# A change to a kernel

A Trainium2 kernel in raw Bass. Each change is traced through the code before it is run; then its result is given, and at the end why.

## The inputs

From the reference program:

~~~python
kernel_name = 'mk_gnn_preln_d1_gnn_r16_673c24'
~~~

The reference program's inputs, by name, type and shape:

~~~text
x: float32 [1024, 512]
src: int32 [16384]
dst: int32 [16384]
L0_gnn_cond: float32 [16, 256, 512]
L0_gnn_bn_w: float32 [512]
L0_gnn_bn_b: float32 [512]
L0_gnn_gcn_in_w: float32 [512, 512]
L0_gnn_gcn_in_b: float32 [512]
L0_gnn_gcn_out_w: float32 [512, 512]
L0_gnn_gcn_out_b: float32 [512]
L0_gnn_Wq: float32 [4, 512, 512]
L0_gnn_Wk: float32 [4, 512, 512]
L0_gnn_Wv: float32 [4, 512, 512]
L0_gnn_Wo: float32 [4, 512, 512]
L0_gnn_ln2_w: float32 [4, 512]
L0_gnn_ln2_b: float32 [4, 512]
L0_gnn_ln3_w: float32 [4, 512]
L0_gnn_ln3_b: float32 [4, 512]
L0_gnn_geglu_w: float32 [4, 512, 4096]
L0_gnn_geglu_b: float32 [4, 4096]
L0_gnn_ffo_w: float32 [4, 2048, 512]
L0_gnn_ffo_b: float32 [4, 512]
~~~

## The kernel

This version passes the check below. Parts that the changes do not touch are left out, as marked.

~~~python
import concourse.bass as bass
from concourse import mybir
from contextlib import ExitStack
def gnn_preln_kernel(
    nc: bass.Bass,
    x: bass.AP,
    src: bass.AP,
    dst: bass.AP,
    condT: bass.AP,
    pieces: bass.AP,
    cols: bass.AP,
    rows: bass.AP,
    out: bass.AP,
):
# ... lines 15 to 24 left out
    NT, KC = N // P, D // P
    GROUPS = condT.shape[0]
    M = condT.shape[3] // 2
    PAIRS = 4
# ... lines 29 to 32 left out
    UNITS = GROUPS * PAIRS
    MG = 8
    PIECES = 4 * MG
# ... lines 36 to 41 stand in the diff
    SET_PIECES = [DOWN_PIECE[q] + 1 + c for q in range(MG - 1) for c in range(2)]
    FIRST_ORDER = (0, 1, 2, 3, 8, 9, 4, 5, 6, 7)
    COL = {"bn_w": 0, "bn_b": 4, "ln2_w": 8, "ln2_b": 24, "ln3_w": 40, "ln3_b": 56, "geglu_b": 72}
# ... lines 45 to 50 left out
    G_FIRST, G_STEP = 15, 14
# ... lines 52 to 60 left out
    with ExitStack() as ctx:
        def sb(name, shape, dt, where=ctx):
            return where.enter_context(nc.sbuf_tensor(name, shape, dt))
        def sem(name):
            return ctx.enter_context(nc.semaphore(name))
        stage = sb("stage", [P, 2, 1024], f32)
        o_full = sb("o_full", [P, PAIRS, P], f32)
# ... lines 68 to 110 left out
        (oT_hi, oT_lo), (sums_s,) = overlay(
            [("oT_hi", [P, PAIRS, P], f32r), ("oT_lo", [P, PAIRS, P], f32r)],
            [("sums_s", [P, 4, 256], f32)])
        (h,), (oh_s, oh_d, iota0, iota1, shift, minus, before, ones16, ind, ge, per_col, need_row), (_, raw0) = overlay(
            [("h", [P, NT, D], f32)],
            [("oh_s", [P, RING, P], f16), ("oh_d", [P, RING, HALF], f16), ("iota0", [P, SLOTS + 1], f16),
             ("iota1", [P, HALF], f16), ("shift", [P, HALF], f16), ("minus", [P, P], f16),
             ("before", [P, P], f16), ("ones16", [P, P], f16), ("ind", [P, NT, P], f16),
             ("ge", [P, SLOTS], f16), ("per_col", [P, NT], f16), ("need_row", [P, P], f16)],
# ... lines 120 to 204 left out
        ps = ctx.enter_context(nc.psum_tensor("ps", [P, 8, 512], f32))
# ... lines 206 to 241 left out
        w_hi_ok, w_ok = sem("w_hi_ok"), sem("w_ok")
# ... lines 243 to 252 left out
        o_hi_ok, o_ok, wo_mm, h_att, z3_ok, h_bias = (sem("o_hi_ok"), sem("o_ok"), sem("wo_mm"),
                                                      sem("h_att"), sem("z3_ok"), sem("h_bias"))
        t3_mm, full3_ok, x3_hi_ok, x3_ok = sem("t3_mm"), sem("full3_ok"), sem("x3_hi_ok"), sem("x3_ok")
        u_mm, gel_ok, ff_ok, f_hi_ok, f_ok, ffo_mm, h_ffo = (
            sem("u_mm"), sem("gel_ok"), sem("ff_ok"), sem("f_hi_ok"), sem("f_ok"), sem("ffo_mm"),
            sem("h_ffo"))
# ... lines 259 to 265 stand in the diff
            eng.sem_inc(waited, 1)
        def bits(ap):
            return ap.bitcast(f32)
# ... lines 269 to 277 left out
        def set_piece(q, c):
            return DOWN_PIECE[q - 1] + 1 + c
        def set_place(part, c):
            return (wg_hi, wg_lo)[part][:, 1 - c].rearrange("p k v n -> p (k v n)")[:, 0:7 * 256]\
                .rearrange("p (b n) -> p b n", n=256)
# ... lines 283 to 292 stand in the diff
                    4: (xT3_hi, xT3_lo)[part][1][:, 0:2, :]}[n]
        def x_block(n, tiles):
            row, col = {11: (0, 0), 12: (0, 1), 21: (1, 0), 22: (1, 1)}[n]
            return z3[:, 4 * col + tiles.start:4 * col + tiles.stop, 256 * row:256 * row + 256]
# ... lines 297 to 299 left out
            return t_place(part, n)[:, :, tiles.start * P:tiles.stop * P].rearrange("p k (t n) -> p t k n", n=P)
        def t_whole(n, tiles):
            return t_sum(n, tiles).rearrange("p t (k n) -> p t k n", n=P)
# ... lines 303 to 309 stand in the diff
            sp.dma_start(ends_i[:, 1, :], dst).then_inc(ends_in, 16)
            for half in range(2):
                r = slice(half * NT // 2, (half + 1) * NT // 2)
# ... lines 313 to 315 left out
            def piece(n, slot, first=False):
                if not first:
                    sp.wait_ge(w_ok, n - 1)
                sp.dma_start(stage[:, slot, :], pieces[FIRST_ORDER[n]]).then_inc(stage_in[slot], 16)
# ... lines 320 to 331 left out
            for n in range(7, FIRST_PIECES):
                piece(n, n % 2)
            sp.wait_ge(w_ok, FIRST_PIECES)
            def load_raw(g):
                sp.dma_start(stage[:, :, :].rearrange("p a n -> p (a n)"),
# ... lines 337 to 341 left out
            with sp.Fori(0, L) as l:
# ... lines 343 to 346 left out
                def load_piece(r, at):
                    sp.wait_ge(w_ok, FIRST_PIECES + PIECES * l + r - 1)
                    sp.dma_start(stage[:, r % 2, :], pieces[FIRST_PIECES + PIECES * l + at])                      .then_inc(stage_in[r % 2], 16)
# ... lines 350 to 353 left out
                def load_set(q, c):
                    r = set_piece(q, c)
                    place = stage[:, r % 2, :].rearrange("p (b k n) -> p b k n", b=4, k=2)
                    sp.wait_ge(w_ok, FIRST_PIECES + PIECES * l + r - 1)
                    for v in range(2):
                        part = pieces[bass.ds(FIRST_PIECES + PIECES * l + 4 * q - 1, 2)]                            .rearrange("r p (k v n) -> p r k v n", k=2, v=2)[:, :, :, v, c * P:(c + 1) * P]
                        for row in range(2):
                            sp.dma_start(place[:, (1 + row, 3 * row)[v]], part[:, row]).then_inc(set_in[c], 16)
# ... lines 362 to 372 left out
                sp.wait_ge(w_ok, FIRST_PIECES + PIECES * l + DOWN_PIECE[MG - 1] + 1)
# ... lines 374 to 377 left out
                sp.wait_ge(w_ok, FIRST_PIECES + PIECES * l + PIECES)
# ... lines 379 to 381 left out
            sp.wait_ge(w_ok, FIRST_PIECES + PIECES * L)
# ... lines 383 to 393 left out
        def _(pool):
            pool.sem_inc(f_ok, 2)
            pool.sem_inc(x3_ok, 2)
# ... lines 397 to 415 left out
            def rsqrt(k):
                wait_apart(pool, ln, 2 * k + 2)
                pool.tensor_scalar(veps[:, :], mv[:, 1:2], EPS, None, ALU.add).then_inc(rs, 1)
                pool.wait_ge(rs, 2 * k + 1)
                pool.tensor_tensor(rstd[:, :], veps[:, :], mhalf[:, 0:1], ALU.pow).then_inc(rs, 1)
            def w_low(n, slot, hi, lo):
                pool.wait_ge(w_hi_ok, n + 1)
                pool.tensor_tensor(lo, stage[:, slot, :], bits(hi), ALU.subtract).then_inc(w_ok, 1)
            pool.wait_ge(d5_ok, 1)
            pool.wait_ge(iota_ok, 1)
            pool.tensor_tensor(d_low[:, :, :], d5[:, 0, :].unsqueeze(2).broadcast_to([P, CHUNKS, 32]),
                               iota0[:, 0:32].unsqueeze(1).broadcast_to([P, CHUNKS, 32]),
                               ALU.subtract).then_inc(d_low_ok, 1)
            for half in range(2):
                part = slice(half * NT // 2, (half + 1) * NT // 2)
                pool.wait_ge(x_ln, NT * half + NT)
                pool.tensor_scalar(x_veps[:, part], x_mv[:, part, 1], EPS, None, ALU.add).then_inc(x_rs, 1)
# ... lines 433 to 435 left out
                pool.tensor_tensor(x_nm[:, part], x_mv[:, part, 0], x_rstd[:, part], ALU.mult).then_inc(x_rs, 1)
                pool.wait_ge(x_rs, 4 * half + 3)
                pool.tensor_scalar(x_nm[:, part], x_nm[:, part], -1.0, None, ALU.mult).then_inc(x_rs, 1)
# ... lines 439 to 441 left out
            pool.tensor_scalar(x_veps[:, 0:KC], x_mv[:, 0:KC, 1], EPS, None, ALU.add).then_inc(b_rs, 1)
# ... lines 443 to 446 left out
            def zero_q():
                pool.memset(bits(qbd_hi[:, :, :, :]), 0.0).then_inc(qb_zero, 1)
                pool.memset(bits(qbd_lo[:, :, :, :]), 0.0).then_inc(qb_zero, 1)
# ... lines 450 to 457 left out
            with pool.Fori(0, L) as l:
                norm0 = 2 * NT * l
                def x2_low(g):
                    pool.wait_ge(x2_hi_ok, GROUPS * l + g + 1)
                    pool.tensor_tensor(xT2_lo[:, :, :].rearrange("p k n -> p (k n)"), full[:, 0, :],
                                       bits(xT2_hi[:, :, :].rearrange("p k n -> p (k n)")),
                                       ALU.subtract).then_inc(x2_ok, 1)
# ... lines 465 to 470 left out
                def x3_low(t):
                    r = slice(t % 4 * P, (t % 4 + 1) * P)
                    pool.wait_ge(x3_hi_ok, NT * l + t + 1)
                    for ks in (slice(0, 2), slice(2, KC)):
                        last = pool.tensor_tensor(xT3_lo[t // 4][:, ks, r],
                                                  z3[:, t, :].rearrange("p (k n) -> p k n", n=P)[:, ks, :],
                                                  bits(xT3_hi[t // 4][:, ks, r]), ALU.subtract)
                    last.then_inc(x3_ok, 1)
                def f_low(q, s, half, c):
                    pool.wait_ge(f_hi_ok, 32 * l + 4 * q + s + 1)
                    pool.tensor_tensor(f_lo[q % 2][:, c, half * HALF:(half + 1) * HALF], ff[:, s % 2, :],
                                       bits(f_hi[q % 2][:, c, half * HALF:(half + 1) * HALF]),
                                       ALU.subtract).then_inc(f_ok, 1)
                def down_low(q):
                    r = DOWN_PIECE[q]
                    w_low(FIRST_PIECES + PIECES * l + r, r % 2, down_place(0, q), down_place(1, q))
                def ahead_low(m):
                    r = AHEAD_PIECE[m]
                    w_low(FIRST_PIECES + PIECES * l + r, r % 2, attn_place(0, m // 2, m % 2), attn_place(1, m // 2, m % 2))
# ... lines 490 to 517 stand in the diff
                    f_low(q, 3, 0, 1)
                    if q + 1 < MG:
                        set_low(q + 1, 1)
# ... lines 521 to 523 left out
                wait_apart(pool, f_ok, 2 + 32 * l + 32)
# ... lines 525 to 530 left out
        def _(act):
            def w_high(n, slot, place):
                wait_apart(act, stage_in[slot], 8 * n + (16 if slot == 0 else 8))
                act.activation(place, stage[:, slot, :], ACT.Copy).then_inc(w_hi_ok, 1)
            def cond_high(n, slot, part, raw):
                act.activation(cond_hi[slot][:, 2 * part:2 * part + 2, :].rearrange("p k n -> p (k n)"), raw[:, part, :],
                               ACT.Copy).then_inc(c_hi, 1)
            act.wait_ge(col_mm, 1)
            act.activation(per_col[:, :], ps[:, 0, 0:NT], ACT.Copy).then_inc(col_ok, 1)
            act.activation(deg[:, :], ps[:, 0, 0:NT], ACT.Copy).then_inc(col_ok, 1)
# ... lines 541 to 546 left out
            act.activation(need[0:NT, :], ps[0:NT, 1, 0:1], ACT.Copy, scale=1.0 / P, bias=(P - 1) / 2 / P)\
                .then_inc(need_ok, 1)
            act.wait_ge(need_ok, 1)
            act.activation(need[0:NT, :], need[0:NT, :], ACT.Copy, bias=ROUND).then_inc(need_ok, 1)
# ... lines 551 to 560 left out
            def z1_of(t):
                act.wait_ge(x_rs, 4)
                act.activation(z1[:, t, :], x1[:, t, :], ACT.Identity, scale=x_rstd[:, t:t + 1],
                               bias=x_nm[:, t:t + 1]).then_inc(x0_ok, 1)
# ... lines 565 to 569 left out
            def y_high(k):
                act.wait_ge(bn_ok, 3)
                act.activation(yT_hi[:, k, :], x0T[:, k, :], ACT.Identity, scale=bn[:, k:k + 1],
                               bias=bn[:, KC + k:KC + k + 1]).then_inc(y_hi, 1)
            def y_by_scalar(k):
                act.activation(y_place(k), x0T[:, k, :], ACT.Identity, scale=bn[:, k:k + 1],
                               bias=bn[:, KC + k:KC + k + 1]).then_inc(y_far, 1)
            def xs_high(use, t):
                act.wait_ge(xs_ok, NT * use + t + 1)
                act.activation(xs_hi[:, t, :], xs_of(use, t), ACT.Copy).then_inc(xs_hi_ok, 1)
# ... lines 580 to 584 left out
            def sign(c):
                if c >= RING:
                    act.wait_ge(oh_used, c - RING + 1)
                act.activation(oh_d[:, c % RING, 0:SLOTS + 1], iota0[:, :], ACT.Sign, scale=-1.0,
                               bias=chunk[:, c:c + 1])\
# ... lines 590 to 610 left out
            for t in range(NT):
                first = G_FIRST + 1 + G_STEP * t
# ... lines 613 to 668 left out
            with act.Fori(0, L) as l:
                def raw_here(n):
                    wait_apart(act, raw_in, 16 * GROUPS * l + 16 * n + 16)
                def v_high(u, mc, slot, bank=V_BANK):
                    act.wait_ge(v_mm, u + 1)
                    act.activation(v_hi[:, slot, mc, :], ps[:, bank, :], ACT.Copy).then_inc(v_hi_ok, 1)
                def k_high(u):
                    act.wait_ge(k_mm, u + 1)
                    act.activation(kT_hi[:, :], ps[:, K_BANK, :], ACT.Copy).then_inc(k_hi_ok, 1)
# ... lines 678 to 681 left out
                def q_copy(g):
                    act.wait_ge(q_mm, g + 1)
                    act.activation(q_sb[:, :], ps[:, Y_BANK, :], ACT.Copy, scale=Q_SCALE).then_inc(q_ok, 1)
# ... lines 685 to 692 left out
                def o_high(g):
                    act.wait_ge(o_part_ok, 2 + PAIRS * g + PAIRS)
                    act.activation(oT_hi[:, :, :], o_full[:, :, :], ACT.Copy).then_inc(o_hi_ok, 1)
                def x3_high(t):
                    wait_apart(act, t3_mm, NT * l + t + 1)
                    for k in range(KC):
                        last = act.activation(z3[:, t, k * P:(k + 1) * P],
                                              ps[:, T3_BANK[t], k * P:(k + 1) * P], ACT.Identity,
                                              scale=cols_sb[:, bass.ds(COL["ln3_w"] + KC * l + k, 1)],
                                              bias=cols_sb[:, bass.ds(COL["ln3_b"] + KC * l + k, 1)])
# ... lines 703 to 707 left out
                def piece_high(r, place):
                    wait_apart(act, stage_in[r % 2], 16 * (FIRST_PIECES // 2 + LOADS * l + loads(r)))
                    act.activation(place, stage[:, r % 2, :], ACT.Copy).then_inc(w_hi_ok, 1)
                def up_high(r):
                    piece_high(r, up_place(0, 0, r))
                def unit(u, g, p, par, last=False, first=False, opens_last=False):
# ... lines 714 to 717 left out
                    for b in range(2):
                        e = act.activation(pe_[:, b, :], ps[:, S_BANK, b * M:(b + 1) * M], ACT.Exp,
                                           bias=nmx[:, b:b + 1], accum_out=rsum[:, b:b + 1])
# ... lines 721 to 731 left out
                    if p == 0 and not first:
# ... lines 733 to 740 left out
                    act.activation(pT[:, :, 0, :], ps[:, T_BANK, :].rearrange("p (c n) -> p c n", n=P),
                                   ACT.Copy)\
# ... lines 743 to 753 left out
                def body(g, par, last=False, ahead=True):
                    u, gg = UNITS * l + PAIRS * g, GROUPS * l + g
                    for p in range(1, 4):
                        unit(u + p, gg, p, par, last)
                        if ahead and p == 2:
                            raw_here(g + 2)
                            cond_high(g + 2, par, 0, stage)
                        if ahead and p == 3:
# ... lines 762 to 774 stand in the diff
                q_high(GROUPS * l)
                unit(UNITS * l, GROUPS * l, 0, 0, first=True)
# ... lines 777 to 780 left out
                body(GROUPS - 1, 1, last=True, ahead=False)
                o_high(GROUPS * l + GROUPS - 1)
# ... lines 783 to 789 stand in the diff
                    r = DOWN_PIECE[q]
                    piece_high(r, down_place(0, q))
                def ahead_high(m):
                    r = AHEAD_PIECE[m]
                    piece_high(r, attn_place(0, m // 2, m % 2))
# ... lines 795 to 809 stand in the diff
                        act.wait_ge(wo_mm, GROUPS * l + GROUPS)
                    act.wait_ge(t_ok, 8 * l + 4 * part + {1: 1, 3: 2, 2: 3}[n])
# ... lines 812 to 818 stand in the diff
                    if q == 1 and s == 0:
                        act.wait_ge(t_lo_ok, 7 * l + 7)
# ... lines 821 to 865 stand in the diff
                    if q + 1 < MG:
                        sums_high(q + 1, 0)
                    f_high(q, 2, 1, 1)
                    set_gelu(q, 1, 1)
                    f_high(q, 3, 0, 1)
# ... lines 871 to 879 stand in the diff
                for m in range(5, 8):
                    ahead_high(m)
            act.wait_ge(w_ok, FIRST_PIECES + PIECES * L)
            act.wait_ge(c_lo, 2 * GROUPS * L + 2)
            for t in range(NT):
                act.wait_ge(hT_mm, t + 1)
                act.activation(yT_hi[:, :, t * P:(t + 1) * P],
                               ps[:, t, :].rearrange("p (k n) -> p k n", n=P), ACT.Copy).then_inc(y_hi, 1)
            act.wait_ge(at_in, 16)
            for t in range(NT):
                act.activation(at_hi[:, t, :], at16b[:, t, :], ACT.Copy, bias=FLUSHES * MID_LOW)\
# ... lines 891 to 896 left out
            for t in range(NT):
                act.wait_ge(res_in[t // (NT // 2)], 16)
                act.activation(z_end(t), x_end(t), ACT.Identity, scale=x_rstd[:, t:t + 1], bias=x_nm[:, t:t + 1])\
                    .then_inc(x_end_ok, 1)
        @block.vector
        def _(dve):
# ... lines 903 to 931 left out
            dve.tensor_scalar(pay_half[:, :, 1], ends_i[:, 1, :], 1.0, -0.5, ALU.add, ALU.mult).then_inc(pay_ok, 1)
            dve.tensor_scalar(pay_half[:, :, 0], low_i[:, :], -0.5, None, ALU.mult).then_inc(pay_ok, 1)
            dve.tensor_scalar(lane_of, iota1[:, 0:P], P + 0.5, None, ALU.subtract).then_inc(pay_ok, 1)
# ... lines 935 to 956 left out
            dve.tensor_reduce(pos, pos_in.rearrange("p b c -> p c b"), AX.X, ALU.add).then_inc(pos_ok, 1)
            dve.wait_ge(pos_ok, 2)
            dve.tensor_scalar(chunk_up, pos, 1.0 / P, ROUND, ALU.mult, ALU.add).then_inc(pos_ok, 1)
            dve.wait_ge(pos_ok, 3)
            dve.tensor_scalar(chunk[:, :], chunk_up, ROUND, 0.5, ALU.subtract, ALU.add).then_inc(pos_ok, 1)
            dve.wait_ge(pos_ok, 4)
            dve.scalar_tensor_tensor(lane[:, :], chunk[:, :], -float(P), pos, ALU.mult, ALU.add).then_inc(pos_ok, 1)
# ... lines 964 to 997 left out
            def cond_low(n, slot, part, raw):
                wait_apart(dve, c_hi, 2 * n + part + 1)
                place = slice(2 * part, 2 * part + 2)
                dve.tensor_tensor(cond_lo[slot][:, place, :].rearrange("p k n -> p (k n)"), raw[:, part, :],
                                  bits(cond_hi[slot][:, place, :].rearrange("p k n -> p (k n)")), ALU.subtract)\
                    .then_inc(c_lo, 1)
# ... lines 1004 to 1226 left out
            with dve.Fori(0, L) as l:
# ... lines 1228 to 1315 left out
                def residual(g, k):
                    dve.wait_ge(wo_mm, GROUPS * l + g + 1)
                    dve.tensor_tensor(h[:, g, :], h[:, g, :], ps[:, Y_BANK, :], ALU.add).then_inc(h_att, 1)
                    wait_apart(dve, h_att, GROUPS * l + g + 2)
                    norm_stats(k, [h[:, g, :]])
                def z3_of(g, k):
                    norm_wait(k)
                    dve.tensor_scalar(z3[:, g, :], h[:, g, :], mv[:, 0:1], rstd[:, 0:1],
                                      ALU.subtract, ALU.mult).then_inc(z3_ok, 1)
                    if not (isinstance(g, int) and g >= NT - 2):
                        add_bias(g)
                def add_bias(g):
                    dve.wait_ge(z3_ok, GROUPS * l + g + 1)
                    dve.tensor_tensor(h[:, g, :], h[:, g, :], bias_row[:, :], ALU.add).then_inc(h_bias, 1)
                def up_low(r):
                    n = FIRST_PIECES + PIECES * l + r
                    wait_apart(dve, w_hi_ok, n + 1)
                    dve.tensor_tensor(up_place(1, 0, r), stage[:, r, :], bits(up_place(0, 0, r)), ALU.subtract)\
                        .then_inc(w_ok, 1)
                def x2_low(g):
                    dve.wait_ge(x2_hi_ok, g + 1)
                    dve.tensor_tensor(xT2_lo[:, :, :].rearrange("p k n -> p (k n)"), full[:, 0, :],
                                      bits(xT2_hi[:, :, :].rearrange("p k n -> p (k n)")),
                                      ALU.subtract).then_inc(x2_ok, 1)
                def x3_low(t):
                    r = slice(t % 4 * P, (t % 4 + 1) * P)
                    wait_apart(dve, x3_hi_ok, NT * l + t + 1)
                    wait_apart(dve, x3_ok, 2 + NT * l + t)
                    dve.tensor_tensor(xT3_lo[t // 4][:, :, r], z3[:, t, :].rearrange("p (k n) -> p k n", n=P),
                                      bits(xT3_hi[t // 4][:, :, r]), ALU.subtract).then_inc(x3_ok, 1)
                def body(g, par, last=False, ahead=True):
# ... lines 1347 to 1349 left out
                    if ahead:
                        cond_low(GROUPS * l + g + 2, par, 0, stage)
                    if not last:
                        unit(u + 4, gg + 1, 0, 1 - par, t=g + 1)
                        if ahead:
                            cond_low(GROUPS * l + g + 2, par, 1, stage)
                    else:
                        o_part(u + 3, 3)
                        x3_low(5)
                        o_low(gg)
                x2_full(GROUPS * l)
# ... lines 1361 to 1369 stand in the diff
                unit(UNITS * l, GROUPS * l, 0, 0, first=True)
                dve.wait_ge(row_in, 16 * l + 32)
                body(0, 0)
# ... lines 1373 to 1378 left out
                def value_bias(q, c):
                    return cols_sb[:, bass.ds(COL["geglu_b"] + 32 * l + 2 * q + c, 1)]
                def mlp_step(s):
                    n = 32 * l + s
                    dve.wait_ge(f_ok, n + 1)
                    dve.wait_ge(gel_ok, n + 1)
                    dve.scalar_tensor_tensor(ff[:, s % 2, :], ps[:, step_bank(0, 0, s, 0), :], value_bias(0, s % 2),
                                             gel[:, s % 2, :], ALU.add, ALU.mult).then_inc(ff_ok, 1)
                def t_sums(part, which):
                    for n in which:
                        a, b, after = {1: (12, 11, 0), 3: (22, 12, 0), 2: (22, 11, 1), 4: (21, 22, 3)}[n]
                        wait_apart(dve, x3_ok, 2 + NT * l + (NT - 1, NT)[part])
                        if after:
                            dve.wait_ge(t_ok, 8 * l + 4 * part + after)
                        dve.tensor_tensor(t_sum(n, T_TILES[part]), x_block(a, T_TILES[part]), x_block(b, T_TILES[part]),
                                          ALU.subtract).then_inc(t_ok, 1)
                def t_low(n, part):
                    wait_apart(dve, t_hi_ok, 7 * l + 3 * part + {1: 1, 3: 2, 2: 3}[n])
                    dve.tensor_tensor(t_split(1, n, T_TILES[part]), t_whole(n, T_TILES[part]),
                                      bits(t_split(0, n, T_TILES[part])), ALU.subtract).then_inc(t_lo_ok, 1)
                def t4_low():
                    wait_apart(dve, t_hi_ok, 7 * l + 7)
# ... lines 1401 to 1407 stand in the diff
                    wait_apart(dve, set_in[c], 64 * ((MG - 1) * l + q))
                    dve.wait_ge(w_ok, FIRST_PIECES + PIECES * l + before_it + 1)
                    dve.tensor_tensor(s1, a21, a22, ALU.add).then_inc(s_ok, 1)
                    dve.tensor_tensor(s3, a11, a21, ALU.subtract).then_inc(s_ok, 1)
                    dve.wait_ge(s_ok, 4 * n + 1)
                    dve.tensor_tensor(s2, s1, a11, ALU.subtract).then_inc(s_ok, 1)
# ... lines 1414 to 1420 stand in the diff
                    dve.tensor_tensor(pre, ps[:, y, :], pre, ALU.add).then_inc(sum_ok, 1)
                    dve.wait_ge(block_mm, 7 * n + 3)
                    dve.wait_ge(sum_ok, 5 * n + 1)
                    dve.tensor_tensor(pre_5, ps[:, z, :], pre, ALU.add).then_inc(sum_ok, 1)
                    dve.wait_ge(block_mm, 7 * n + 4)
# ... lines 1426 to 1445 stand in the diff
                        dve.wait_ge(ffo_mm, 64 * l + 8 * q + t + 1)
                        dve.tensor_tensor(h[:, t, :], h[:, t, :], ps[:, down_bank(q, t), :], ALU.add)\
                            .then_inc(h_ffo, 1)
                        if q == MG - 1 and t == 1:
                            wait_apart(dve, h_ffo, 64 * l + 64 - NT + 1)
                            norm_stats(norm0 + 2 * NT, [h[:, 0, :]])
                add_bias(NT - 2)
                x3_low(NT - 2)
                t_sums(0, (1,))
                residual(NT - 1, norm0 + 2 * NT - 1)
# ... lines 1456 to 1478 stand in the diff
                        set_last(q, 0)
                    set_first(q, 1)
# ... lines 1481 to 1493 stand in the diff
            for t in range(NT):
                dve.wait_ge(y_hi, KC + t + 1)
                y_end = slice(t * P, (t + 1) * P)
                dve.tensor_tensor(yT_lo[:, :, y_end], ps[:, t, :].rearrange("p (k n) -> p k n", n=P),
                                  bits(yT_hi[:, :, y_end]), ALU.subtract).then_inc(y_lo, 1)
            gcn_end()
        @block.tensor
        def _(pe):
            def product(bank, steps, first=True, last=True):
                n = len(steps)
                for i, (l_hi, l_lo, r_hi, r_lo) in enumerate(steps):
                    pe.matmul(bank, l_hi, r_hi, start=(first and i == 0), stop=False)
                    pe.matmul(bank, l_hi, r_lo, start=False, stop=False)
                    end = pe.matmul(bank, l_lo, r_hi, start=False, stop=(last and i == n - 1))
# ... lines 1508 to 1545 left out
            for c in range(CHUNKS):
# ... lines 1547 to 1567 left out
                if c in range(G_FIRST, G_FIRST + G_STEP * NT, G_STEP):
                    t = (c - G_FIRST) // G_STEP
                    if t == 0:
                        pe.wait_ge(y_lo, KC)
                        pe.wait_ge(w_ok, 2)
# ... lines 1573 to 1681 left out
            with pe.Fori(0, L) as l:
# ... lines 1683 to 1732 left out
                def q_product(g, first=False):
                    pe.wait_ge(x2_ok, g + 1)
                    if not first:
# ... lines 1736 to 1747 left out
                def t3(t):
                    pe.wait_ge(z3_ok, NT * l + t + 1)
# ... lines 1750 to 1759 left out
                                     xT3_hi[half][:, k, r], xT3_lo[half][:, k, r]) for k in range(KC)])
                def mlp_step(j, a, s):
# ... lines 1762 to 1768 stand in the diff
                        pe.matmul(ps[:, bank, :], hi[:, a, r], moving[0][:, n, :], start=(first and n == 0), stop=False,
                                  skip_group_check=True)
                        pe.matmul(ps[:, bank, :], hi[:, a, r], moving[1][:, n, :], start=False, stop=False,
# ... lines 1772 to 1805 stand in the diff
                    if not (first or last and p == 3):
                        k_product(u + 1, (p + 1) % 4, par if p < 3 else 1 - par)
# ... lines 1808 to 1813 left out
                    if p == 3 and last:
                        pe.wait_ge(w_ok, FIRST_PIECES + PIECES * l + 2)
                        pe.wait_ge(x3_ok, 2 + NT * l + 2)
                        mlp_product(0, 0, 0, 0, slice(0, 2 * P))
                    if not first:
# ... lines 1819 to 1842 left out
                    if p == 3 and last:
                        t3(5)
                        pe.wait_ge(x3_ok, 2 + NT * l + 4)
# ... lines 1846 to 1854 left out
                pe.wait_ge(w_ok, PIECES * l + FIRST_PIECES)
# ... lines 1856 to 1860 left out
                q_product(GROUPS * l, first=True)
# ... lines 1862 to 1867 left out
                unit(UNITS * l, GROUPS * l, 0, 0, first=True)
# ... lines 1869 to 1875 left out
                def down_product(q):
                    pe.wait_ge(w_ok, FIRST_PIECES + PIECES * l + DOWN_PIECE[q] + 1)
                    pe.wait_ge(f_ok, 2 + 32 * l + 4 * q + 4)
# ... lines 1879 to 1886 stand in the diff
                                                            for c in range(2)]).then_inc(ffo_mm, 1)
                pe.wait_ge(o_part_ok, 2 + UNITS * l + UNITS - 1)
                t3(6)
                mlp_product(0, 0, 0, 1, slice(2 * P, HALF)).then_inc(u_mm, 1)
# ... lines 1891 to 1893 left out
                mlp_product(0, 0, 1, 1).then_inc(u_mm, 1)
                t3(7)
                pe.wait_ge(x3_ok, 2 + NT * l + 6)
                mlp_product(0, 0, 2, 0, slice(0, 2 * P))
                pe.wait_ge(ff_ok, 32 * l + 1)
                mlp_product(0, 0, 2, 1, slice(0, 2 * P))
                pe.wait_ge(x3_ok, 2 + NT * l + NT)
# ... lines 1901 to 1911 stand in the diff
                    last = pe.transpose(ps[:, t, k * P:(k + 1) * P], h[:, t, k * P:(k + 1) * P], ident[:, :])
                last.then_inc(hT_mm, 1)
            pe.wait_ge(w_ok, FIRST_PIECES + PIECES * L)
# ... lines 1915 to 1955 left out
~~~

## The check

Each version is built for the chip and then run in the instruction-level simulator with its race detector on. The run must end, and the outputs must be finite and agree with the reference within bounds. A version can fail by a data race, a semaphore race, a deadlock, NaN or inf, wrong values, a read of memory that it has not written, or a refusal by the build. The simulator fills memory that was never written with NaN and refuses most reads of bytes that still belong to an earlier tile.

## Change 1, to the kernel above

~~~diff
--- before.py
+++ after.py
@@ -36,6 +36,7 @@
     FIRST_PIECES = 10
     SETS = 2 * (MG - 1)
     A11, A12, A22, S1, S2, S3, S4 = range(7)
+    A21 = S1
     DOWN_PIECE = [2, 6, 10, 14, 18, 22, 25, 28]
     AHEAD_PIECE = [5, 9, 13, 17, 21, 29, 30, 31]
     LOADS = (PIECES - SETS) // 2
@@ -259,7 +260,7 @@
         block_mm, p1_ok, sum_ok, s_ok, a_hi_ok = (sem("block_mm"), sem("p1_ok"), sem("sum_ok"), sem("s_ok"),
                                                   sem("a_hi_ok"))
         set_in = [sem("set_in0"), sem("set_in1")]
-        t_ok, t_hi_ok, t_lo_ok = sem("t_ok"), sem("t_hi_ok"), sem("t_lo_ok")
+        t_ok, t_hi_ok, t_lo_ok, x12_mm = sem("t_ok"), sem("t_hi_ok"), sem("t_lo_ok"), sem("x12_mm")
         block = ctx.enter_context(nc.Block())
         def wait_apart(eng, on, value):
             eng.wait_ge(on, value)
@@ -283,10 +284,13 @@
         def loads(r):
             others = [n for n in range(r + 1) if n % 2 == r % 2 and n not in SET_PIECES]
             return len(others)
+        def short_set(l, q, c):
+            return (SETS - 1) * l + 2 * (q - 1) + c - 1
         def set_banks(q, c):
             return range(0, 4) if (q + c) % 2 == 0 else range(4, 8)
         def down_bank(q, t):
-            return 4 + t % 4 if q % 2 == 0 or q == MG - 1 else t % 4
+            c = t // 4 if q < MG - 1 else 1 - t // 4
+            return set_banks(min(q + 1, MG - 1), c)[t % 4]
         def t_place(part, n):
             w = (w_hi, w_lo)[part]
             return {1: w[:, 3, 0:2, :], 2: w[:, 3, 2:4, :], 3: w[:, 2, 2:4, :],
@@ -303,7 +307,6 @@
         T_TILES = (slice(0, 3), slice(3, 4))
         pre = full[:, 0, :]
         pre_5 = full[:, 1, :]
-        value = o_full[:, :, :].rearrange("p a n -> p (a n)")
         @block.sync
         def _(sp):
             sp.dma_start(ends_i[:, 0, :], src).then_inc(ends_in, 16)
@@ -490,28 +493,39 @@
                 def set_low(q, c):
                     r = set_piece(q, c)
                     hi, lo = set_place(0, c), set_place(1, c)
+                    full_set = (q, c) == (1, 0)
+                    if not full_set:
+                        pool.wait_ge(s_ok, 4 * (short_set(l, q, c) + 1))
                     pool.wait_ge(a_hi_ok, SETS * l + 2 * (q - 1) + c + 1)
                     pool.tensor_tensor(lo[:, 0:3, :], stage[:, r % 2, 256:1024].rearrange("p (b n) -> p b n", n=256),
                                        bits(hi[:, 0:3, :]), ALU.subtract)
                     pool.wait_ge(w_hi_ok, FIRST_PIECES + PIECES * l + r + 1)
-                    pool.tensor_tensor(lo[:, 3:7, :], sums_s[:, :, :], bits(hi[:, 3:7, :]), ALU.subtract).then_inc(w_ok, 1)
+                    if full_set:
+                        pool.tensor_tensor(lo[:, A21, :], stage[:, r % 2, 0:256], bits(hi[:, A21, :]),
+                                           ALU.subtract).then_inc(w_ok, 1)
+                    else:
+                        pool.tensor_tensor(lo[:, 3:7, :], sums_s[:, :, :], bits(hi[:, 3:7, :]),
+                                           ALU.subtract).then_inc(w_ok, 1)
                 x3_low(0)
                 x3_low(1)
                 rsqrt(norm0 + 2 * NT - 2)
                 rsqrt(norm0 + 2 * NT - 1)
-                pool.wait_ge(z3_ok, NT * l + NT)
+                wait_apart(pool, x3_ok, 2 + NT * l + NT)
                 down_low(0)
+                set_low(1, 0)
                 f_low(0, 0, 0, 0)
                 f_low(0, 1, 0, 1)
-                set_low(1, 0)
                 f_low(0, 2, 1, 0)
                 f_low(0, 3, 1, 1)
                 set_low(1, 1)
                 ahead_low(0)
                 for q in range(1, MG):
-                    down_low(q)
+                    if q > 1:
+                        down_low(q)
                     f_low(q, 0, 1, 0)
                     f_low(q, 1, 0, 0)
+                    if q == 1:
+                        down_low(q)
                     if q + 1 < MG:
                         set_low(q + 1, 0)
                     f_low(q, 2, 1, 1)
@@ -762,13 +776,13 @@
                             cond_high(g + 2, par, 1, stage)
                     if not last:
                         unit(u + 4, gg + 1, 0, 1 - par, opens_last=isinstance(g, int) and g == GROUPS - 2)
-                raw_here(1)
-                for part in range(2):
-                    cond_high(1, 1, part, stage)
                 v_high(UNITS * l, 0, 0, V_BANK)
                 x2_high(GROUPS * l)
                 v_high(UNITS * l + 1, 1, 0, V_BANK + 1)
                 k_high(UNITS * l)
+                raw_here(1)
+                for part in range(2):
+                    cond_high(1, 1, part, stage)
                 q_copy(GROUPS * l)
                 v_high(UNITS * l + 2, 2, 0, V_BANK + 2)
                 act.wait_ge(qb_zero, 2 * l + 2)
@@ -783,7 +797,7 @@
                 def gate_bias(q, c):
                     return cols_sb[:, bass.ds(COL["geglu_b"] + 32 * l + 16 + 2 * q + c, 1)]
                 def gelu(s):
-                    wait_apart(act, u_mm, 4 * l + s + 1)
+                    wait_apart(act, u_mm, 6 * l + s + 1)
                     act.activation(gel[:, s % 2, :], ps[:, step_bank(0, 0, s, 1), :], ACT.Gelu,
                                    bias=gate_bias(0, s % 2)).then_inc(gel_ok, 1)
                 def down_high(q):
@@ -795,15 +809,20 @@
                 def blocks_high(q, c):
                     r = set_piece(q, c)
                     wait_apart(act, set_in[c], 64 * ((MG - 1) * l + q))
-                    if q > 1:
-                        act.wait_ge(block_mm, 7 * (SETS * l + 2 * (q - 2) + c + 1))
+                    if (q, c) == (2, 0):
+                        act.wait_ge(u_mm, 6 * l + 6)
+                    elif q > 1:
+                        act.wait_ge(block_mm, 7 * (short_set(l, q - 1, c) + 1))
                     elif c:
-                        act.wait_ge(u_mm, 4 * l + 4)
+                        act.wait_ge(u_mm, 6 * l + 4)
                     act.activation(set_place(0, c)[:, 0:3, :],
                                    stage[:, r % 2, 256:1024].rearrange("p (b n) -> p b n", n=256), ACT.Copy)\
                         .then_inc(a_hi_ok, 1)
+                def a21_high():
+                    act.activation(set_place(0, 0)[:, A21, :], stage[:, set_piece(1, 0) % 2, 0:256], ACT.Copy)\
+                        .then_inc(w_hi_ok, 1)
                 def sums_high(q, c):
-                    act.wait_ge(s_ok, 4 * (SETS * l + 2 * (q - 1) + c + 1))
+                    act.wait_ge(s_ok, 4 * (short_set(l, q, c) + 1))
                     act.activation(set_place(0, c)[:, 3:7, :], sums_s[:, :, :], ACT.Copy).then_inc(w_hi_ok, 1)
                 def t_high(n, part):
                     if (n, part) == (1, 0):
@@ -812,7 +831,7 @@
                     act.activation(t_split(0, n, T_TILES[part]), t_whole(n, T_TILES[part]), ACT.Copy).then_inc(t_hi_ok, 1)
                 def t4_high():
                     act.wait_ge(t_ok, 8 * l + 8)
-                    act.wait_ge(u_mm, 4 * l + 4)
+                    act.wait_ge(x12_mm, l + 1)
                     act.activation(t_split(0, 4, slice(0, 4)), t_whole(4, slice(0, 4)), ACT.Copy).then_inc(t_hi_ok, 1)
                 def f_high(q, s, half, c):
                     act.wait_ge(ff_ok, 32 * l + 4 * q + s + 1)
@@ -821,45 +840,55 @@
                     act.activation(f_hi[q % 2][:, c, half * HALF:(half + 1) * HALF], ff[:, s % 2, :], ACT.Copy)\
                         .then_inc(f_hi_ok, 1)
                 def p1_copy(q, c):
-                    n = SETS * l + 2 * (q - 1) + c
+                    n = short_set(l, q, c)
                     wait_apart(act, block_mm, 7 * n + 1)
                     act.activation(pre, ps[:, set_banks(q, c)[0], :], ACT.Copy).then_inc(p1_ok, 1)
                 def set_gelu(q, c, e):
-                    n = SETS * l + 2 * (q - 1) + c
+                    n = short_set(l, q, c)
                     wait_apart(act, sum_ok, 5 * n + (3, 5)[e])
                     act.activation(gel[:, e, :], gel[:, e, :], ACT.Gelu, bias=gate_bias(q, c)).then_inc(gel_ok, 1)
+                def full_gelu(e):
+                    x, y, z, v = set_banks(1, 0)
+                    wait_apart(act, u_mm, 6 * l + 5 + e)
+                    act.activation(gel[:, e, :], ps[:, (v, y)[e], :], ACT.Gelu, bias=gate_bias(1, 0)).then_inc(gel_ok, 1)
                 x3_high(6)
                 gelu(0)
                 down_high(0)
                 t_high(1, 0)
+                blocks_high(1, 0)
+                a21_high()
                 t_high(3, 0)
                 x3_high(7)
                 f_high(0, 0, 0, 0)
+                gelu(1)
                 t_high(2, 0)
-                gelu(1)
-                blocks_high(1, 0)
                 f_high(0, 1, 0, 1)
                 for n in (1, 3, 2):
                     t_high(n, 1)
-                sums_high(1, 0)
                 gelu(2)
                 f_high(0, 2, 1, 0)
                 gelu(3)
+                blocks_high(1, 1)
+                sums_high(1, 1)
+                f_high(0, 3, 1, 1)
                 t4_high()
-                f_high(0, 3, 1, 1)
-                blocks_high(1, 1)
-                p1_copy(1, 0)
-                sums_high(1, 1)
                 ahead_high(0)
                 for q in range(1, MG):
                     if q > 1:
                         p1_copy(q, 0)
-                    down_high(q)
-                    set_gelu(q, 0, 0)
+                        down_high(q)
+                        set_gelu(q, 0, 0)
+                    else:
+                        full_gelu(0)
                     f_high(q, 0, 1, 0)
-                    set_gelu(q, 0, 1)
+                    if q > 1:
+                        set_gelu(q, 0, 1)
+                    else:
+                        full_gelu(1)
                     p1_copy(q, 1)
                     f_high(q, 1, 0, 0)
+                    if q == 1:
+                        down_high(q)
                     if q + 1 < MG:
                         blocks_high(q + 1, 0)
                     set_gelu(q, 1, 0)
@@ -871,9 +900,9 @@
                     if q + 1 < MG:
                         blocks_high(q + 1, 1)
                         sums_high(q + 1, 1)
-                    if q < 5:
+                    if 1 <= q < 5:
                         ahead_high(q)
-                act.wait_ge(block_mm, 7 * SETS * l + 7 * SETS)
+                act.wait_ge(block_mm, 7 * (short_set(l, MG - 1, 1) + 1))
                 raw_here(GROUPS)
                 for part in range(2):
                     cond_high(GROUPS, 0, part, stage)
@@ -1361,9 +1390,9 @@
                 v_low(UNITS * l, 0, 0, V_BANK)
                 x2_low(GROUPS * l)
                 v_low(UNITS * l + 1, 1, 0, V_BANK + 1)
-                cond_low(GROUPS * l + 1, 1, 0, stage)
                 k_low(UNITS * l)
-                cond_low(GROUPS * l + 1, 1, 1, stage)
+                for part in range(2):
+                    cond_low(GROUPS * l + 1, 1, part, stage)
                 v_low(UNITS * l + 2, 2, 0, V_BANK + 2)
                 q_low(GROUPS * l)
                 maxima(UNITS * l)
@@ -1401,7 +1430,7 @@
                     dve.tensor_tensor(t_split(1, 4, slice(0, 4)), t_whole(4, slice(0, 4)),
                                       bits(t_split(0, 4, slice(0, 4))), ALU.subtract).then_inc(t_lo_ok, 1)
                 def weight_sums(q, c):
-                    r, n = set_piece(q, c), SETS * l + 2 * (q - 1) + c
+                    r, n = set_piece(q, c), short_set(l, q, c)
                     a21, a11, a12, a22 = (stage[:, r % 2, 256 * m:256 * m + 256] for m in range(4))
                     s1, s2, s3, s4 = (sums_s[:, m, :] for m in range(4))
                     before_it = set_piece(q, 0) if c else set_piece(q - 1, 1) if q > 1 else 0
@@ -1414,7 +1443,7 @@
                     dve.wait_ge(s_ok, 4 * n + 3)
                     dve.tensor_tensor(s4, a12, s2, ALU.subtract).then_inc(s_ok, 1)
                 def set_first(q, c):
-                    n = SETS * l + 2 * (q - 1) + c
+                    n = short_set(l, q, c)
                     x, y, z, v = set_banks(q, c)
                     wait_apart(dve, block_mm, 7 * n + 2)
                     dve.wait_ge(p1_ok, n + 1)
@@ -1426,20 +1455,27 @@
                     dve.wait_ge(sum_ok, 5 * n + 2)
                     dve.tensor_tensor(gel[:, 0, :], ps[:, v, :], pre_5, ALU.add).then_inc(sum_ok, 1)
                 def set_last(q, c):
-                    n, e = SETS * l + 2 * (q - 1) + c, 32 * l + 4 * q + 2 * c
+                    n, e = short_set(l, q, c), 32 * l + 4 * q + 2 * c
                     x, y, z, v = set_banks(q, c)
                     wait_apart(dve, block_mm, 7 * n + 6)
-                    dve.scalar_tensor_tensor(value, ps[:, z, :], value_bias(q, c), pre, ALU.add, ALU.add)\
+                    dve.scalar_tensor_tensor(ps[:, z, :], ps[:, z, :], value_bias(q, c), pre, ALU.add, ALU.add)\
                         .then_inc(sum_ok, 1)
                     dve.wait_ge(f_ok, e + 1)
                     dve.wait_ge(gel_ok, e + 1)
                     dve.wait_ge(sum_ok, 5 * n + 4)
-                    dve.tensor_tensor(ff[:, 0, :], value, gel[:, 0, :], ALU.mult).then_inc(ff_ok, 1)
+                    dve.tensor_tensor(ff[:, 0, :], ps[:, z, :], gel[:, 0, :], ALU.mult).then_inc(ff_ok, 1)
                     dve.wait_ge(block_mm, 7 * n + 7)
                     dve.tensor_tensor(gel[:, 1, :], ps[:, v, :], pre, ALU.add).then_inc(sum_ok, 1)
                     dve.wait_ge(f_ok, e + 2)
                     dve.wait_ge(gel_ok, e + 2)
                     dve.scalar_tensor_tensor(ff[:, 1, :], ps[:, x, :], value_bias(q, c), gel[:, 1, :],
+                                             ALU.add, ALU.mult).then_inc(ff_ok, 1)
+                def full_set(e):
+                    x, y, z, v = set_banks(1, 0)
+                    n = 32 * l + 4 + e
+                    dve.wait_ge(f_ok, n + 1)
+                    dve.wait_ge(gel_ok, n + 1)
+                    dve.scalar_tensor_tensor(ff[:, e, :], ps[:, (z, x)[e], :], value_bias(1, 0), gel[:, e, :],
                                              ALU.add, ALU.mult).then_inc(ff_ok, 1)
                 def add_down(q, tiles):
                     for t in tiles:
@@ -1456,23 +1492,22 @@
                 t_sums(0, (3,))
                 z3_of(NT - 1, norm0 + 2 * NT - 1)
                 mlp_step(0)
+                t_low(1, 0)
                 t_sums(0, (2, 4))
-                t_low(1, 0)
                 x3_low(NT - 1)
-                t_low(3, 0)
                 mlp_step(1)
                 t_sums(1, (1, 3, 2, 4))
+                t_low(3, 0)
                 t_low(2, 0)
-                weight_sums(1, 0)
+                mlp_step(2)
+                weight_sums(1, 1)
                 for n in (1, 3, 2):
                     t_low(n, 1)
-                mlp_step(2)
                 add_bias(NT - 1)
                 mlp_step(3)
                 t4_low()
-                set_first(1, 0)
-                weight_sums(1, 1)
-                set_last(1, 0)
+                for e in range(2):
+                    full_set(e)
                 for q in range(1, MG):
                     if q > 1:
                         set_first(q, 0)
@@ -1481,13 +1516,13 @@
                     if q + 1 < MG:
                         weight_sums(q + 1, 0)
                     set_last(q, 1)
-                    add_down(q - 1, range(2))
+                    add_down(q - 1, range(3))
                     if q + 1 < MG:
                         weight_sums(q + 1, 1)
                     else:
                         for part in range(2):
                             cond_low(GROUPS * l + GROUPS, 0, part, stage)
-                    add_down(q - 1, range(2, NT))
+                    add_down(q - 1, range(3, NT))
                 add_down(MG - 1, range(NT))
                 wait_apart(dve, h_ffo, 64 * l + 64)
                 z2_of(0, norm0 + 2 * NT, z2_first)
@@ -1762,7 +1797,7 @@
                     pe.wait_ge(ff_ok, 32 * l + 8 * j + 4 * a + s - 1)
                     mlp_product(j, a, s, 0)
                     mlp_product(j, a, s, 1).then_inc(u_mm, 1)
-                def block_product(bank, a, c, moving, first=True):
+                def block_steps(bank, a, c, moving, first=True):
                     hi, lo = set_place(0, c), set_place(1, c)
                     for n in range(2):
                         r = slice(n * P, (n + 1) * P)
@@ -1772,34 +1807,52 @@
                                   skip_group_check=True)
                         last = pe.matmul(ps[:, bank, :], lo[:, a, r], moving[0][:, n, :], start=False, stop=(n == 1),
                                          skip_group_check=True)
-                    last.then_inc(block_mm, 1)
+                    return last
+                def block_product(bank, a, c, moving, first=True):
+                    block_steps(bank, a, c, moving, first).then_inc(block_mm, 1)
                 def moving_t(n):
                     return t_place(0, n), t_place(1, n)
                 def moving_x(n):
-                    row, col = {11: (0, 0), 21: (1, 0), 22: (1, 1)}[n]
+                    row, col = {11: (0, 0), 12: (0, 1), 21: (1, 0), 22: (1, 1)}[n]
                     return xT3_hi[col][:, 2 * row:2 * row + 2, :], xT3_lo[col][:, 2 * row:2 * row + 2, :]
+                def full_product():
+                    x, y, z, v = set_banks(1, 0)
+                    pe.wait_ge(w_ok, FIRST_PIECES + PIECES * l + set_piece(1, 0) + 1)
+                    block_steps(z, A11, 0, moving_x(12))
+                    block_steps(v, A21, 0, moving_x(12)).then_inc(x12_mm, 1)
+                    block_steps(z, A12, 0, moving_x(22), first=False)
+                    block_steps(v, A22, 0, moving_x(22), first=False).then_inc(u_mm, 1)
+                    block_steps(x, A11, 0, moving_x(11))
+                    block_steps(y, A21, 0, moving_x(11))
+                    block_steps(x, A12, 0, moving_x(21), first=False)
+                    block_steps(y, A22, 0, moving_x(21), first=False).then_inc(u_mm, 1)
                 def set_product(q, c):
-                    n = SETS * l + 2 * (q - 1) + c
+                    n = short_set(l, q, c)
                     x, y, z, v = set_banks(q, c)
+                    def bank_free(i):
+                        if q > 1 and c == 0:
+                            pe.wait_ge(h_ffo, 64 * l + 8 * (q - 2) + 5 + i)
                     pe.wait_ge(w_ok, FIRST_PIECES + PIECES * l + set_piece(q, c) + 1)
-                    if c == 0 and q > 1:
-                        pe.wait_ge(ff_ok, 32 * l + 4 * q)
-                    elif q > 1:
-                        pe.wait_ge(h_ffo, 64 * l + 8 * (q - 1))
-                    elif c:
+                    if q == 1:
                         pe.wait_ge(ff_ok, 32 * l + 4)
+                    elif (q, c) == (2, 0):
+                        pe.wait_ge(ff_ok, 32 * l + 8)
+                    bank_free(0)
                     block_product(x, A11, c, moving_x(11))
-                    if (q, c) == (1, 0):
+                    if q == 1:
                         pe.wait_ge(t_lo_ok, 7 * l + 6)
+                    bank_free(1)
                     block_product(y, S2, c, moving_t(2))
+                    bank_free(2)
                     block_product(z, S1, c, moving_t(1))
+                    bank_free(3)
                     block_product(v, S3, c, moving_t(3))
                     pe.wait_ge(p1_ok, n + 1)
                     block_product(x, A12, c, moving_x(21), first=False)
                     pe.wait_ge(sum_ok, 5 * n + 2)
                     block_product(z, S4, c, moving_x(22), first=False)
                     pe.wait_ge(sum_ok, 5 * n + 3)
-                    if (q, c) == (1, 0):
+                    if q == 1:
                         pe.wait_ge(t_lo_ok, 7 * l + 7)
                     block_product(v, A22, c, moving_t(4), first=False)
                 def unit(u, g, p, par, last=False, first=False, opens_last=False, group0=False):
@@ -1879,8 +1932,10 @@
                     if q < MG - 1:
                         pe.wait_ge(ff_ok, 32 * l + 4 * q + 6)
                     for t in range(NT):
-                        if t >= 4 or q == MG - 1:
-                            pe.wait_ge(h_ffo, 64 * l + 8 * q + t - 3)
+                        if q == MG - 1 and t < 4:
+                            pe.wait_ge(h_ffo, 64 * l + 8 * q - 3 + t)
+                        elif t == 4:
+                            pe.wait_ge(ff_ok, 32 * l + 4 * q + 8)
                         r = slice(t * P, (t + 1) * P)
                         product(ps[:, down_bank(q, t), :], [(f_hi[q % 2][:, c, r], f_lo[q % 2][:, c, r],
                                                              wf_hi[:, q % 2, c, :], wf_lo[:, q % 2, c, :])
@@ -1901,11 +1956,15 @@
                 mlp_product(0, 0, 2, 0, slice(2 * P, HALF))
                 mlp_product(0, 0, 2, 1, slice(2 * P, HALF)).then_inc(u_mm, 1)
                 mlp_step(0, 0, 3)
-                for q in range(1, MG):
+                full_product()
+                set_product(1, 1)
+                down_product(0)
+                for q in range(2, MG):
                     for c in range(2):
                         set_product(q, c)
                     down_product(q - 1)
                 down_product(MG - 1)
+                pe.wait_ge(h_ffo, 64 * l + 64 - 4)
             for t in range(NT):
                 pe.wait_ge(h_ffo, 64 * L - NT + t + 1)
                 for k in range(KC):
~~~

### Trace

1. Inventory, in diff order.
- `A21 = S1`: index 3 of a set block.
- `x12_mm`: new semaphore.
- `short_set`: numbers 13 sets per layer instead of 14.
- `down_bank`: PSUM banks remapped.
- `value` alias of `o_full` removed.
- Pool: `set_low` split, x3_ok wait, pieces reordered.
- ACT: raw_here/cond_high moved, u_mm now 6 per layer, `a21_high`, `full_gelu`, waits in `blocks_high` and `t4_high`.
- DVE: cond_low order, `set_last` writes PSUM bank z in place, `full_set`, t_low/t_sums order, add_down split at 3.
- PE: `block_steps`, `full_product`, `set_product` waits through `bank_free`, `down_product` waits, loop order, end wait on h_ffo.

2. Set numbering. `(SETS - 1) * l + 2 * (q - 1) + c - 1` gives (1,1) → 0, (2,0) → 1, (7,1) → 12 at l=0, and (1,1) → 13 at l=1. Each set gives 7 block_mm, 5 sum_ok, 4 s_ok and 1 p1_ok. (1,0) must give none of these. PE uses `block_steps` for it and DVE calls neither weight_sums nor set_first for it. The numbering closes.

3. w_hi_ok and w_ok order at l=0. ACT handles piece 2 by down_high(0), piece 3 by a21_high, piece 4 by sums_high(1,1), then piece 5 by ahead_high(0) and piece 6 by down_high(1). Pool issues down_low(0), set_low(1,0), set_low(1,1), ahead_low(0), then down_low(1). Both follow piece order, so `FIRST_PIECES + PIECES * l + r + 1` names the right increment. For the full set, lo block 3 is written from stage 0:256, which is a21 in weight_sums' split. Blocks 0 to 2 are a11, a12, a22, so every block read by full_product is written.

4. Can the opening stall? full_product waits for w_ok 14. That needs blocks_high(1,0) and a21_high, which follow t_high(1,0), whose sum is DVE's t_sums(0,(1,)), issued before the MLP steps. t4_high waits for x12_mm 1, raised after the two products that read x12, independent of t4. DVE mlp_step(2) needs gel_ok 3. ACT's gelu(2) comes after t_high(n,1), fed by t_sums(1,...), which DVE issues earlier. weight_sums(1,1) waits for w_ok 14, met without it. No cycle shows here.

5. u_mm: four MLP steps, then the z,v group and the x,y group of full_product, makes 6. full_gelu(0) waits for 5 and reads v; full_gelu(1) waits for 6 and reads y. full_set(0) reads z and full_set(1) reads x. Value and gate banks agree. gel slots were last read by mlp_step(2) and (3), and ACT passed ff_ok 3 and 4 in f_high(0,2) and f_high(0,3) first.

6. Does the in-place `ps[:, z, :]` write collide? block_mm 7n+6 is the last PE write of z in the set, and the later down product waits for ff_ok. The PSUM page allows VectorE fp32 writes, and each instruction has at most one PSUM tensor input. The read waits for sum_ok 5n+4. This is orderly.

7. Bank reuse. down_bank(0,t): t 0..3 → set_banks(1,0)=4..7; t 4..7 → set_banks(1,1)=0..3. The wait `32 * l + 4 * q + 6` gives ff_ok 6, both full_set reads. At t=4, `32 * l + 4 * q + 8` gives 8, both reads of set (1,1). set_product(2,0) on 0..3 waits for ff_ok 8 and h_ffo 5+i, the adds of tiles 4..7. set_product(2,1) on 4..7 follows in PE order, with tiles 0..3 already added. Middle trip q=3: set (4,0) is on 0..3, down(3) tiles 0..3 on the same banks, with ff_ok 18; t=4 waits for 20. Correct.

8. Trip q=6: the first wait is ff_ok 30, and t=4 waits for 24+8=32, the last set's final product. Does DVE supply 32? The count is mlp_step 4, full_set 2, set_last(1,1) 2, and q=2..7 two sets of two each, 24. The sum is exactly 32.

9. Trip q=7, `down_product(MG - 1)`. Tiles 0..3 take `if q == MG - 1 and t < 4`, h_ffo 53..56, the adds of down(6) tiles 4..7, which DVE issues in add_down(6, range(3, NT)). These pass. At t=4 the first branch is false and `elif t == 4` has no guard on q. PE waits for ff_ok ≥ 32·0+28+8 = 36. Only 32 increments exist in layer 0.

10. Could ff_ok start above zero, or could later work reach 36? ACT's f_high waits for `32 * l + 4 * q + s + 1` and PE for `32 * l + 1` after the first MLP product, so the scheme has no offset, unlike f_ok and x3_ok with their printed sem_inc of 2. The next increment belongs to layer 1's mlp_step(0). DVE reaches that only after `add_down(MG - 1, range(NT))`, whose tile 4 waits for ffo_mm 56+5=61. That increment comes from PE's tile 4 product, which stands behind the wait. ACT and Pool raise no ff_ok in the printed lines. In the last layer there is no later layer at all.

11. Remaining places. p1_copy(1,1) overwrites `pre` after t4_high has passed; for later sets, ACT first passes set_gelu on sum_ok 5n+5, the last read of `pre`. blocks_high(2,0) waits for u_mm 6, the end of full_product. blocks_high(2,1) waits for block_mm 7, the end of set (1,1). MLP step_bank lines are left out; full_product begins after PE has waited for ff_ok 2, while set (1,1) waits for 4. No printed line shows an earlier race. The final h_ffo 60 wait would be reachable only past the stuck tile.

12. Weighing: the 36 in step 9 exceeds every possible ff_ok value at that point on any schedule, and the DVE and PE waits close a cycle in the first layer. The forecast is a hang of PE at tile 4 of the last down product, with DVE waiting on ffo_mm. A race through the unseen step banks is only a remote possibility.

Verdict before the run: it deadlocks (chance of passing: 3 in 100).

### Result

The version deadlocked.

~~~text
DeadlockException: Deadlock detected!
simulate(): machine quiescent with 42 timeline(s) still parked — deadlock:
  core 0 I-11800: parked on SemWait { wait: SyncWait { sync_type: semaphore, id: 230, ant_name: Some("ff_ok"), wait_mode: sem_ge_reg, wait_value: None, wait_reg: Some("PE_tmp_11705") }, receive_overhead_ns: 29 }
  core
~~~

## Trying a fix

Step 9 found it: the parked `ff_ok` wait, with its count in `PE_tmp_11705` and the message cut afterwards, fits 36 asked against 32 supplied. Restrict that wait to `q < MG - 1`; at q=7, `h_ffo` 53 already covers banks 4 to 7, last read at 49 to 52.

~~~diff
--- before.py
+++ after.py
@@ -1935,5 +1935,5 @@
                         if q == MG - 1 and t < 4:
                             pe.wait_ge(h_ffo, 64 * l + 8 * q - 3 + t)
-                        elif t == 4:
+                        elif q < MG - 1 and t == 4:
                             pe.wait_ge(ff_ok, 32 * l + 4 * q + 8)
                         r = slice(t * P, (t + 1) * P)
~~~

Tiles 4 to 7 of the last down product then follow tiles 0 to 3, whose `h_ffo` waits reach 56, past every read of their banks. Trips q=0 to 6 keep `ff_ok` counts 8 to 32, and the end wait for 60 becomes reachable. The added risk is a fault hidden behind the hang, such as a next-layer bank use or stage reuse in left-out lines. The printed counts close, so passing is likely. Chance of passing: 85 in 100.

The patched version passed the check.

The run confirms that dropping the `ff_ok` wait for q=7 ends the hang and that nothing it hid fails in the simulator; the patched version was not run on a chip. The patch cures the fault and gives up nothing of the change. The remaining `h_ffo` waits of q=7 order the bank reuse. The forecast's left-out lines remain unread. The printed lines show no other place to mend.

## Why change 1 failed

A wait for a count above every count that can be reached before it never ends; the rule comes from the code. Before change 1, tile 4 of the last down product waited for `h_ffo` at 64l+57, the add of that product's own tile 0, whose bank it reused, and that count is reachable. A chip would hang too (not run); the Trainium skill's page "Debugging Trainium Hangs" lists unsatisfiable semaphore waits as a cause.

The trace in hindsight. Step 9 decided it, step 8 had supplied the count, and step 10 closed the cycle; all three hold. The runs settle step 10's doubt about an offset or a hidden increment of `ff_ok`: PE parked on that semaphore, and removing the one wait let the run end. They also bear out step 4, that the opening does not stall, since the patched version passes with those lines unchanged. Step 11 left the MLP step banks open because `step_bank` is not printed. The patched version keeps those lines and passes the simulator with its race detector, which settles nothing about the chip.

To carry over. When a wait's formula looks ahead to the next trip's increments (here `4 * q + 8`), evaluate it at the last trip against the total that the layer's increments reach. Check too that an `elif` after a compound condition does not catch the special trip.
